# A change to a kernel

A Trainium2 kernel in raw Bass. Each change is traced through the code before it is run; then its result is given, and at the end why.

## The inputs

From the reference program:

~~~python
kernel_name = 'mk_cond_seq_d4_seqx_r4_3467d0'
~~~

The reference program's inputs, by name, type and shape:

~~~text
x: float32 [16, 256, 256]
cond_256: float32 [16, 64]
L0_cond_attn_gamma_w: float32 [256, 64]
L0_cond_attn_beta_w: float32 [256, 64]
L0_cond_W_q: float32 [256, 256]
L0_cond_W_k: float32 [256, 256]
L0_cond_W_v: float32 [256, 256]
L0_cond_W_o: float32 [256, 256]
L0_cond_attn_alpha_w: float32 [256, 64]
L0_cond_ffn_gamma_w: float32 [256, 64]
L0_cond_ffn_beta_w: float32 [256, 64]
L0_cond_gate_w: float32 [1024, 256]
L0_cond_hidden_w: float32 [1024, 256]
L0_cond_out_w: float32 [256, 1024]
L0_cond_out_b: float32 [256]
L0_cond_ffn_alpha_w: float32 [256, 64]
L1_cond_norm_w: float32 [256, 64]
L1_cond_up_w: float32 [2048, 256]
L1_cond_down_w: float32 [256, 1024]
L2_cond_Wd: float32 [128, 256]
L2_cond_bd: float32 [128]
L2_cond_Wu: float32 [256, 128]
L2_cond_bu: float32 [256]
L2_cond_Wdd: float32 [32768, 64]
L2_cond_bdd: float32 [32768]
L2_cond_Wdu: float32 [32768, 64]
L2_cond_bdu: float32 [32768]
L3_cond_weight: float32 [256]
L3_cond_bias: float32 [256]
L3_cond_lin_w: float32 [256, 64]
L3_cond_lin_b: float32 [256]
~~~

## The kernel

This version passes the check below. Parts that the changes do not touch are left out, as marked.

~~~python
from contextlib import ExitStack
import concourse.bass as bass
from concourse import mybir
F32 = mybir.dt.float32
F32R = mybir.dt.float32r
BF16 = mybir.dt.bfloat16
ALU = mybir.AluOpType
ACT = mybir.ActivationFunctionType
AX_X = mybir.AxisListType.X
P = 128
NB, T, D = 16, 256, 256
C = 64
# ... lines 13 to 24 left out
EPS_RMS, EPS_LN = 1e-6, 1e-5
A_GAMMA, A_BETA, NEG_ALPHA, F_GAMMA, F_BETA, F_ALPHA, ALPHA_B, L1_SCALE, OFFSET = range(9)
NPAR = 9
class Batch:
    def __init__(self, i, off=0):
        self.i, self.off = i, off
    def of(self, mul, add=0):
        return self.i * mul + (self.off * mul + add)
    def follows(self):
        return not isinstance(self.i, int) or self.i + self.off > 0
class Count:
    def __init__(self, sem, per=1):
        self.sem, self.per = sem, per
    def at(self, batch, k=None, back=0):
        return batch.of(self.per, (self.per if k is None else k) - back * self.per)
def known(eng, value):
    if not isinstance(value, int):
        eng.compute_val(value)
    return value
def build(nc, xT, condT, w_cond, w_qkvT, w_oT, w_ghT, w_outT, out_b, w_upT, w_downT,
          w_hyper, head_rows, adapt_w, adapt_b, bd, bu, ln_w, ln_b, lin_b, ident_in, out):
    with ExitStack() as ctx:
        def sb(name, shape, dt=F32, stack=ctx):
            return stack.enter_context(nc.sbuf_tensor(name, shape, dt))
        def sem(name, per=1):
            return Count(ctx.enter_context(nc.semaphore(name)), per)
        bank = [ctx.enter_context(nc.psum_tensor(f"bank{i}", [P, 512], F32)) for i in range(8)]
        def halves(i):
            return bank[i][:].rearrange("p (a n) -> p a n", a=2)
# ... lines 54 to 76 left out
        mean_w = sb("mean_w", [P, P])
# ... lines 78 to 83 left out
        eps_rms, eps_ln, idle, pool_idle = (columns[:, i:i + 1] for i in range(4))
# ... lines 85 to 89 left out
        h1 = sb("h1", [P, DC, T])
# ... lines 91 to 107 left out
        h2 = sb("h2", [P, DC, T])
# ... lines 109 to 138 left out
        h3 = sb("h3", [P, DC, T])
# ... lines 140 to 152 left out
        x3 = sb("x3", [P, DC, T])
        adapt = sb("adapt", [P, 512])
        adapt_h = sb("adapt_h", [P, T])
        xc = sb("xc", [P, DC, T])
        sq4 = adapt[:].rearrange("p (c t) -> p c t", c=DC)
        y4 = sb("y4", [P, T])
# ... lines 159 to 162 left out
        n1_act, n1_pe, n1_dve = sem("n1_act", 3), sem("n1_pe"), sem("n1_dve", 6)
        n2_act, n2_pe, n2_dve, n2_hi = sem("n2_act", 3), sem("n2_pe"), sem("n2_dve", 7), sem("n2_hi")
        n3_act, n3_pe, n3_dve, n3_hi = sem("n3_act", 3), sem("n3_pe"), sem("n3_dve", 7), sem("n3_hi")
        n4_act, n4_pe, n4_dve = sem("n4_act", 2), sem("n4_pe", 2), sem("n4_dve", 5)
        q_mm, k_mm, v_mm = sem("q_mm"), sem("k_mm"), sem("v_mm", TT)
        qk_hi, qk_lo, v_ready = sem("qk_hi", 2), sem("qk_lo", 2), sem("v_ready", 2)
        max_mm, max_red = sem("max_mm", 16), sem("max_red", 16)
        max_t, max_row = sem("max_t"), sem("max_row")
        s_mm, s_exp, pv_mm = sem("s_mm", 16), sem("s_exp", 16), sem("pv_mm", 4)
        den_act, o_dve = sem("den_act", 4), sem("o_dve", 16)
        wo_mm, x1_dve = sem("wo_mm"), sem("x1_dve", 2)
        g_mm, g_silu, g_dve, g_hi, g_lo = (sem(n, FC) for n in ("g_mm", "g_silu", "g_dve", "g_hi", "g_lo"))
        fo_mm, x2_dve = sem("fo_mm", FC), sem("x2_dve", 4)
        u_mm, u_gelu, u_dve = sem("u_mm", 8), sem("u_gelu", 8), sem("u_dve", 8)
        q_dve, qT_mm, qT_dve = sem("q_dve", 14), sem("qT_mm", 2), sem("qT_dve", 2)
# ... lines 178 to 183 stand in the diff
        down_in, cond_mm, cond_out, init_dma = sem("down_in"), sem("cond_mm"), sem("cond_out"), sem("init_dma")
        blank, consts, init_dve, init_pool = sem("blank"), sem("consts"), sem("init_dve"), sem("init_pool")
        par_ready = sem("par_ready")
        tanh_act, table, ternary, abs_mm = sem("tanh_act"), sem("table"), sem("ternary"), sem("abs_mm")
        w_hi, w_lo = sem("w_hi"), sem("w_lo")
        hyper_in = [sem(f"hyper_in{i}") for i in range(4)]
        hyper_mm, hyper_ev = sem("hyper_mm"), sem("hyper_ev")
        hyper_out = [sem(f"hyper_out{i}") for i in range(4)]
        TABLE = 9 + 3 * DC
        L0 = 6
        TERNARY = 4 + 3 * 4
        def rows(t):
            return t.rearrange("(c p) t -> p c t", p=P)
        def bat(b):
            return b.of(1)
        def batch_of(tensor, b):
            return tensor[bass.ds(bat(b), 1)].rearrange("o a b -> (o a) b")
        def whole(eng, run):
            run(Batch(0), None, None, Batch(1))
            run(Batch(1), Batch(0), None, Batch(2))
            run(Batch(2), Batch(1), Batch(0), Batch(3))
            with eng.Fori(3, NB - 1) as i:
                run(Batch(i), Batch(i, -1), Batch(i, -2), Batch(i, 1))
            run(Batch(NB - 1), Batch(NB - 2), Batch(NB - 3), None)
            run(None, Batch(NB - 1), Batch(NB - 2), None)
            run(None, None, Batch(NB - 1), None)
        def starts(b):
            return b is not None and not b.follows()
        with nc.Block() as block:
            @block.sync
            def _(sp):
                def load_x(b):
                    if b.follows():
                        sp.wait_ge(n1_dve.sem, n1_dve.at(b, back=1))
                    sp.dma_start(x_in[:], rows(batch_of(xT, b))).then_inc(x_in_dma.sem, 16)
                    sp.dma_start(par_a1[:].rearrange("p k c -> p (k c)"),
                                 batch_of(cond_dram, b)[:, A_GAMMA * DC:(A_BETA + 1) * DC]).then_inc(x_in_dma.sem, 16)
                def stack_qk(b):
                    for x, dram in enumerate((q_dram, k_dram)):
                        hi_value = known(sp, qk_hi.at(b, x + 1))
                        lo_value = known(sp, qk_lo.at(b, x + 1))
                        if b.follows():
                            left_value = known(sp, stack_dma.at(b, back=1))
# ... lines 227 to 243 left out
                    for a in range(2):
# ... lines 245 to 247 left out
                        for rows_at, part in ((even, 0), (odd, 0), (third, 1)):
                            src = k_dram[:, part].rearrange("(m a r) n -> a r m n", a=2, r=DH)[a]
                            to = k_stack[rows_at].rearrange("r (m a) n -> r a m n", a=2)[:, a]
                            sp.dma_start(to.bitcast(F32), src).then_inc(stack_dma.sem, 16)
# ... lines 252 to 260 left out
                def run(a, f, g, nxt):
                    if nxt:
                        load_x(nxt)
                    if a:
                        load_res(a)
                    if f:
                        if f.follows():
                            sp.wait_ge(n3_dve.sem, n3_dve.at(f, back=1))
# ... lines 269 to 297 left out
                    if nxt:
                        stack_qk(nxt)
# ... lines 300 to 302 left out
                for c in range(DC):
                    sp.dma_start(x_in[:, c, :], rows(batch_of(xT, Batch(0)))[:, c, :]).then_inc(x_in_dma.sem, 16)
# ... lines 305 to 324 left out
                sp.wait_ge(init_dma.sem, 32)
                stack_qk(Batch(0))
                sp.wait_ge(cond_out.sem, 16)
                whole(sp, run)
                sp.wait_ge(out_dma.sem, 16 * NB)
            @block.gpsimd
            def _(pool):
                def layer_out(b):
                    pool.wait_ge(adapt_dma.sem, adapt_dma.at(b))
                    pool.wait_ge(n4_dve.sem, n4_dve.at(b))
                    pool.tensor_tensor(xc[:], xc[:], y4[:].rearrange("p (o t) -> p o t", o=1).broadcast_to([P, DC, T]), ALU.mult)\
                        .then_inc(x5_pool.sem, 1)
                    pool.wait_ge(x5_pool.sem, x5_pool.at(b, 1))
                    pool.tensor_tensor(pool_idle, pool_idle, pool_idle, ALU.mult).then_inc(x5_pool.sem, 1)
# ... lines 339 to 347 stand in the diff
                            pool.tensor_tensor(act_lo[:, c % 3, :], act_f[:, c % 2, :], act_hi[:, c % 3, :].bitcast(F32),
                                               ALU.subtract).then_inc(g_lo.sem, 1)
                    if g:
                        if starts(g):
                            pool.wait_ge(table.sem, TABLE)
                            pool.wait_ge(consts.sem, 6)
# ... lines 354 to 359 stand in the diff
                        pool.wait_ge(hyper_mm.sem, n - 3)
                    pool.dma_start(hyper[:, n % 4, :], w_hyper[:, n * HYW:(n + 1) * HYW]).then_inc(hyper_in[n % 4].sem, 16)
                hyper_load(0)
                pool.memset(pool_idle, 0.0).then_inc(init_pool.sem, 1)
                pool.memset(k_stack[:].bitcast(F32), 0.0).then_inc(init_pool.sem, 1)
                for n in range(1, NHY):
                    hyper_load(n)
                    if L0 <= n < L0 + NRAW:
                        _, hi, lo = raw[n - L0]
                        pool.wait_ge(w_hi.sem, n - L0 + 1)
                        pool.tensor_tensor(lo, w_raw[:, n - L0, :], hi.bitcast(F32), ALU.subtract).then_inc(w_lo.sem, 1)
                whole(pool, run)
            @block.tensor
            def _(pe):
                def mean(at, src):
# ... lines 375 to 383 stand in the diff
                        pe.wait_ge(s_exp.sem, s_exp.at(b, back=1))
                    for x, done in ((0, q_mm), (1, k_mm)):
                        for t in range(2):
                            for c in range(DC):
                                mm = pe.matmul(halves(x)[:, t, :], w_qkv[:, c, x * D + t * P:x * D + (t + 1) * P], h1[:, c, :],
                                               start=(c == 0), stop=(c == DC - 1))
                        mm.then_inc(done.sem, 1)
                def project_v(b, t):
                    if t == 0 and b.follows():
                        pe.wait_ge(o_dve.sem, o_dve.at(b, 5, back=1))
                    for c in range(DC):
                        mm = pe.matmul(halves(2)[:, t, :], h1[:, c, t * P:(t + 1) * P], w_qkv[:, c, 2 * D:3 * D],
                                       start=(c == 0), stop=(c == DC - 1))
                    mm.then_inc(v_mm.sem, 1)
                def max_scores(b, n):
# ... lines 399 to 409 left out
                    pe.matmul(bank[n % 3][:], q_stack[:, pair, qt * P:(qt + 1) * P],
                              k_stack[:, 2 * pair:2 * pair + 2, :], start=True, stop=True).then_inc(max_mm.sem, 1)
                def max_turn(b):
                    pe.wait_ge(max_red.sem, max_red.at(b))
                    for t in range(TT):
                        mm = pe.transpose(bank[0][0:H, t * P:(t + 1) * P], neg_max[:, t].rearrange("p a m -> p (a m)"), ident[:])
                    mm.then_inc(max_t.sem, 1)
                def scores(b, h):
                    if h == 0:
                        pe.wait_ge(max_dma.sem, max_dma.at(b))
                        pe.wait_ge(max_row.sem, max_row.at(b))
                    if h >= 2:
                        pe.wait_ge(s_exp.sem, s_exp.at(b, h - 1))
                    for k in range(TT):
                        mm = pe.matmul(halves(h % 2)[:, k, :], k_stack[:, h, k * P:(k + 1) * P], q_stack[:, h // 2, :],
                                       start=True, stop=True)
                    mm.then_inc(s_mm.sem, 1)
                def attend(b, t):
                    pe.wait_ge(s_exp.sem, s_exp.at(b, 4 * t + 4))
                    pe.wait_ge(v_ready.sem, v_ready.at(b))
                    at = halves(2 + t // 2)
                    for k in range(TT):
                        for j in range(4):
                            mm = pe.matmul(at[32 * j:32 * j + 32, t % 2, :], v_aug[:, k, 4 * t + j, :], probs[:, (4 * t + j) % SLOTS, k, :],
                                           start=(k == 0), stop=(k == TT - 1), tile_position=(0, 32 * j))
                    mm.then_inc(pv_mm.sem, 1)
                def project(b):
                    pe.wait_ge(o_dve.sem, o_dve.at(b))
                    for m in range(DC):
                        for c in range(DC):
                            mm = pe.matmul(halves(3)[:, m, :], w_o[:, c, m * P:(m + 1) * P], o_norm[:, c, :],
# ... lines 441 to 450 stand in the diff
                        pe.wait_ge(n2_hi.sem, n2_hi.at(b))
                    if c >= 2:
                        pe.wait_ge(g_dve.sem, g_dve.at(b, c - 1))
                    at = halves(4 + c % 2)
                    for x in range(2):
                        n = 0
                        for w, h in ((gh_hi, h2_hi), (gh_lo, h2_hi), (gh_hi, h2_lo)):
                            for d in range(DC):
                                mm = pe.matmul(at[:, x, :], w[:, d, x * F + c * P:x * F + (c + 1) * P], h[:, d, :],
                                               start=(n == 0), stop=(n == 5))
                                n += 1
                    mm.then_inc(g_mm.sem, 1)
                def ffn_out(b, c):
                    pe.wait_ge(g_lo.sem, g_lo.at(b, c + 1))
                    if c == 0:
                        pe.wait_ge(x1_dve.sem, x1_dve.at(b))
                    for m in range(DC):
                        for n, (w, h) in enumerate(((fo_hi, act_hi), (fo_lo, act_hi), (fo_hi, act_lo))):
                            mm = pe.matmul(halves(3)[:, m, :], w[:, c, m * P:(m + 1) * P], h[:, c % 3, :],
                                           start=(c == 0 and m == 0 and n == 0), stop=(c == FC - 1 and n == 2),
# ... lines 471 to 487 stand in the diff
                    for x in range(2):
                        i = 0
                        for w, h in ((up_hi, h3_hi), (up_lo, h3_hi), (up_hi, h3_lo)):
                            for d in range(DC):
                                mm = pe.matmul(at[:, x, :], h[:, d, t * P:(t + 1) * P],
                                               w[:, d, x * F + c * UW:x * F + (c + 1) * UW], start=(i == 0), stop=(i == 5))
                                i += 1
                    mm.then_inc(u_mm.sem, 1)
                def q_turn(b, t):
                    pe.wait_ge(q_dve.sem, q_dve.at(b, 7 * t + 7))
                    at = bank[7 - t][:].bitcast(BF16).rearrange("p (c n) -> p c n", n=P)
                    if t == 1:
                        pe.wait_ge(u_dve.sem, u_dve.at(b))
# ... lines 501 to 503 left out
                def mlp_down(b, t):
                    pe.wait_ge(u_dve.sem, u_dve.at(b))
                    pe.wait_ge(qT_dve.sem, qT_dve.at(b))
                    for c in range(FC):
                        mm = pe.matmul(halves(7)[:, t, :], q_T[:, t, c, :], down[:, c, :], start=(c == 0), stop=(c == FC - 1))
                    mm.then_inc(d_mm.sem, 1)
                def y_turn(b):
                    pe.wait_ge(y_dve.sem, y_dve.at(b))
                    for m in range(DC):
                        for t in range(TT):
                            mm = pe.transpose(halves(6)[:, m, t * P:(t + 1) * P], mlp_y[:, t, m * P:(m + 1) * P], ident[:])
                    mm.then_inc(yT_mm.sem, 1)
                def adapter_down(b):
                    pe.wait_ge(adapt_w_ready.sem, adapt_w_ready.at(b))
                    pe.wait_ge(x3_dve.sem, x3_dve.at(b))
                    for c in range(DC):
                        mm = pe.matmul(bank[7][:, 0:T], adapt[:, c * BN:(c + 1) * BN], x3[:, c, :], start=(c == 0), stop=(c == DC - 1))
                    mm.then_inc(ad_mm.sem, 1)
                def adapter_up(b):
                    pe.wait_ge(ad_h.sem, ad_h.at(b))
# ... lines 524 to 535 stand in the diff
                        pe.wait_ge(hyper_ev.sem, n - 1)
                    for j in range(4):
                        mm = pe.matmul(bank[6 + n % 2][32 * j:32 * j + 32, :], cond_t[:],
                                       hyper[:, n % 4, j * 512:(j + 1) * 512], start=True, stop=True,
                                       tile_position=(0, 32 * j))
                    mm.then_inc(hyper_mm.sem, 1)
                def run(a, f, g, nxt):
                    if starts(f):
                        pe.wait_ge(abs_mm.sem, 1)
                        pe.wait_ge(ternary.sem, TERNARY)
                        pe.wait_ge(w_hi.sem, NRAW)
                        pe.wait_ge(w_lo.sem, NRAW)
                        pe.wait_ge(hyper_ev.sem, NHY)
# ... lines 549 to 554 stand in the diff
                        if g and c == 6:
                            q_turn(g, 1)
                        if a and c < FC:
                            max_scores(a, 2 * c)
                            max_scores(a, 2 * c + 1)
                        if a and c == FC:
                            if starts(a):
                                pe.wait_ge(small_in.sem, 16 * 6)
                            max_turn(a)
                        if nxt and c == FC:
                            if f:
                                pe.wait_ge(g_dve.sem, g_dve.at(f, 7))
                            norm_a(nxt)
                        if f and c >= 2:
                            ffn_out(f, c - 2)
                        if starts(a) and c in (1, 3, 5, 7):
                            hyper_product(4 + c // 2)
                    if starts(a):
                        hyper_product(8)
                    if g:
                        mlp_down(g, 0)
                    if a:
                        scores(a, 0)
# ... lines 578 to 588 stand in the diff
                        if a:
                            if t < 3:
                                scores(a, 4 * t + 4)
                                scores(a, 4 * t + 5)
                            if t == 2 and f:
                                pe.wait_ge(x2_dve.sem, x2_dve.at(f, DC))
                            attend(a, t)
                            if t < 3:
                                scores(a, 4 * t + 6)
                                scores(a, 4 * t + 7)
                        if starts(a):
                            hyper_product(9 + t)
# ... lines 601 to 630 stand in the diff
                        mm = pe.matmul(bank[5][:, (m * DC + c) * NB:(m * DC + c + 1) * NB],
                                       cond_w[:, m * D + c * P:m * D + (c + 1) * P], cond_t[0:C, 0:NB],
                                       start=True, stop=True)
                mm.then_inc(cond_mm.sem, 1)
                for n in range(1):
                    hyper_product(n)
                pe.wait_ge(qkv_in.sem, 16)
                project_qk(Batch(0))
                project_v(Batch(0), 0)
                project_v(Batch(0), 1)
                for n in range(1, 4):
                    hyper_product(n)
                pe.wait_ge(table.sem, TABLE - 1)
                pe.wait_ge(ternary.sem, 1)
                pe.matmul(bank[5][:, 0:1], ones[:], w_abs, start=True, stop=True).then_inc(abs_mm.sem, 1)
                whole(pe, run)
            @block.scalar
            def _(act):
                def square(dst, src, count):
                    act.activation(dst, src, ACT.Square).then_inc(count.sem, 1)
                def guess(y, bank_n, eps, count, b, k):
                    act.activation(y[:], bank[bank_n][:, 0:T], ACT.Ln, bias=eps).then_inc(count.sem, 1)
                    act.wait_ge(count.sem, count.at(b, k))
                    act.activation(y[:], y[:], ACT.Exp, scale=-0.5).then_inc(count.sem, 1)
                def square_a(b):
# ... lines 656 to 658 left out
                    square(h1[:], x_in[:], n1_act)
                def guess_a(b):
                    act.wait_ge(n1_pe.sem, n1_pe.at(b))
                    if b.follows():
                        act.wait_ge(n1_dve.sem, n1_dve.at(b, back=1))
                    guess(y1, 4, eps_rms, n1_act, b, 2)
                def split_qk(b):
                    if b.follows():
                        act.wait_ge(pv_mm.sem, pv_mm.at(b, back=1))
                    for x, done in ((0, q_mm), (1, k_mm)):
                        act.wait_ge(done.sem, done.at(b))
                        act.activation(qk_split[:, x, :, 0, :], halves(x), ACT.Copy).then_inc(qk_hi.sem, 1)
                def copy_v(b):
                    act.wait_ge(v_mm.sem, v_mm.at(b))
                    to = v_aug[:].rearrange("p k h w -> p (k h) w").rearrange("p (c a j) w -> p c a j w", a=2, j=4)
                    at = bank[2][:].rearrange("p (c a j r) -> p c a j r", a=2, j=4, r=DH)
                    for a in range(2):
                        act.activation(to[:, :, a, :, DH * a:DH * (a + 1)], at[:, :, a], ACT.Copy).then_inc(v_ready.sem, 1)
                def max_row_out(b):
# ... lines 678 to 680 left out
                    act.activation(max_rows, bank[0][0:H, 0:T], ACT.Copy).then_inc(max_row.sem, 1)
                def exps(b, h):
# ... lines 683 to 687 left out
                    act.activation(probs[:, h % SLOTS], halves(h % 2), ACT.Exp, scale=float(H / D) ** 0.5).then_inc(s_exp.sem, 1)
                def den_guess(b, u):
                    act.wait_ge(o_dve.sem, o_dve.at(b, 8 * u + 3))
                    act.activation(den_y[:], den[:], ACT.Ln).then_inc(den_act.sem, 1)
                    act.wait_ge(den_act.sem, den_act.at(b, 2 * u + 1))
                    act.activation(den_y[:], den_y[:], ACT.Exp, scale=-1.0).then_inc(den_act.sem, 1)
                def square_f(b):
# ... lines 695 to 698 left out
                    square(h2[:], x1[:], n2_act)
                def guess_f(b):
                    act.wait_ge(n2_pe.sem, n2_pe.at(b))
                    guess(y2, 4, eps_rms, n2_act, b, 2)
                def hi_f(b):
# ... lines 704 to 706 left out
                    act.activation(h2_hi[:], h2[:], ACT.Copy).then_inc(n2_hi.sem, 1)
                def silu(b, c):
# ... lines 709 to 711 left out
                    act.activation(silu_g[:, c % 2, :], halves(4 + c % 2)[:, 0, :], ACT.Silu).then_inc(g_silu.sem, 1)
# ... lines 713 to 717 left out
                def square_g(b):
                    act.wait_ge(x2_dve.sem, x2_dve.at(b))
                    if b.follows():
                        act.wait_ge(n3_hi.sem, n3_hi.at(b, back=1))
                        act.wait_ge(n3_dve.sem, n3_dve.at(b, back=1))
                    square(h3[:], x2_new[:], n3_act)
                def guess_g(b):
                    act.wait_ge(n3_pe.sem, n3_pe.at(b))
                    guess(y3, 5, eps_rms, n3_act, b, 2)
# ... lines 727 to 731 left out
                def hi_g(b):
                    act.wait_ge(n3_dve.sem, n3_dve.at(b, 6))
                    if b.follows():
                        act.wait_ge(u_mm.sem, u_mm.at(b, back=1))
                    act.activation(h3_hi[:], h3[:], ACT.Copy).then_inc(n3_hi.sem, 1)
                def gelu(b, n):
                    act.wait_ge(u_mm.sem, u_mm.at(b, n + 1))
                    if b.follows() or n > 1:
                        act.wait_ge(u_dve.sem, u_dve.at(b, n - 1))
                    act.activation(gelu_g[:, n % 2, :], halves(7 - n % 2)[:, 1, :], ACT.Gelu).then_inc(u_gelu.sem, 1)
                def square_x(b):
                    act.wait_ge(n4_dve.sem, n4_dve.at(b, 2))
                    square(sq4, xc[:], n4_act)
                def guess_x(b):
# ... lines 746 to 752 stand in the diff
                    act.wait_ge(hyper_mm.sem, n + 1)
                    if n >= 4:
                        act.wait_ge(hyper_out[n % 4].sem, 16 * (n // 4))
                    act.activation(hyper_s[:, n % 4, :], bank[6 + n % 2][:], ACT.Copy, scale=0.1).then_inc(hyper_ev.sem, 1)
                    act.wait_ge(hyper_ev.sem, n + 1)
                    act.dma_start(delta_dram[4 * n:4 * n + 4].rearrange("g r n -> (g r) n"), hyper_s[:, n % 4, :])\
                        .then_inc(hyper_out[n % 4].sem, 16)
                def raw_load(n):
                    src, dst = raw[n][0], w_raw[:, n, :]
                    if len(src.shape) == 3:
                        dst = dst.rearrange("p (c n) -> p c n", n=D)
                    act.dma_start(dst, src).then_inc(raw_in[n].sem, 16)
                def high_part(n):
                    act.wait_ge(raw_in[n].sem, 16)
# ... lines 767 to 770 left out
                def run(a, f, g, nxt):
# ... lines 772 to 784 left out
                    for c in range(FC + 1):
                        if f and c < FC:
                            silu(f, c)
                        if nxt and c == 1:
                            square_a(nxt)
# ... lines 790 to 794 left out
                    if nxt:
                        guess_a(nxt)
# ... lines 797 to 818 left out
                    if nxt:
                        split_qk(nxt)
# ... lines 821 to 836 left out
                    for n in range(8):
                        if f:
                            gelu(f, n)
                        if nxt and n == 1:
                            copy_v(nxt)
# ... lines 842 to 845 left out
                square(h1[:], x_in[:], n1_act)
                act.wait_ge(consts.sem, 4)
                guess_a(Batch(0))
                act.wait_ge(cond_mm.sem, 1)
                act.wait_ge(vec_in.sem, 64)
                for c in range(DC):
                    act.activation(tanh_t[:, c, :], bank[5][:, (14 + c) * NB:(15 + c) * NB], ACT.Tanh,
                                   bias=lin_b_c[:, c:c + 1]).then_inc(tanh_act.sem, 1)
                act.preload_act_table_set("natural_log_exp_and_others")
                for n in range(1):
                    hyper_out_piece(n)
                raw_load(0)
                raw_load(1)
                split_qk(Batch(0))
                act.wait_ge(init_dve.sem, 4)
                copy_v(Batch(0))
                hyper_out_piece(1)
                high_part(0)
                hyper_out_piece(2)
                high_part(1)
                hyper_out_piece(3)
# ... lines 867 to 874 stand in the diff
                    dve.wait_ge(count.sem, count.at(b, k + 2))
                    dve.scalar_tensor_tensor(y[:], v, 3.0, y[:], ALU.subtract, ALU.mult).then_inc(count.sem, 1)
                    dve.wait_ge(count.sem, count.at(b, k + 3))
                def wide(y):
                    return y[:].rearrange("p (o t) -> p o t", o=1).broadcast_to([P, DC, T])
                def norm_a(b):
                    dve.wait_ge(n1_act.sem, n1_act.at(b))
                    newton(b, y1, 4, EPS_RMS, n1_dve, 0)
                    dve.tensor_tensor(h1[:], x_in[:], wide(y1), ALU.mult).then_inc(n1_dve.sem, 1)
                    dve.wait_ge(n1_dve.sem, n1_dve.at(b, 4))
                    for c in range(DC):
                        dve.tensor_scalar(h1[:, c, :], h1[:, c, :], par_a1[:, 0, c:c + 1], par_a1[:, 1, c:c + 1],
                                          ALU.mult, ALU.add).then_inc(n1_dve.sem, 1)
                def low_qk(b):
                    for x in range(2):
                        dve.wait_ge(qk_hi.sem, qk_hi.at(b, x + 1))
                        dve.tensor_tensor(qk_split[:, x, :, 1, :], halves(x), qk_split[:, x, :, 0, :].bitcast(F32), ALU.subtract)\
                            .then_inc(qk_lo.sem, 1)
                def row_max(b, n):
# ... lines 894 to 898 left out
                    dve.tensor_reduce(neg_max[:, qt, :, pair:pair + 1].rearrange("p a o -> p (a o)"), halves(n % 3), AX_X, ALU.max,
                                      negate=True).then_inc(max_red.sem, 1)
                def normalise(b, u):
                    k = 8 * u
                    even, odd = rows_of[:, 0:1], rows_of[:, 1:2]
                    tile, num = halves(2 + u), o_norm[:, u, :]
# ... lines 905 to 912 left out
                    dve.scalar_tensor_tensor(den_raw[:], tile[:, 1, :], even, den_raw[:], ALU.mult, ALU.add).then_inc(o_dve.sem, 1)
# ... lines 914 to 918 left out
                    dve.scalar_tensor_tensor(num, tile[:, 1, :], odd, num, ALU.mult, ALU.add).then_inc(o_dve.sem, 1)
# ... lines 920 to 928 left out
                def residual_1(b):
# ... lines 930 to 933 left out
                    for c in range(DC):
                        dve.scalar_tensor_tensor(x1[:, c, :], halves(3)[:, c, :], par_a2[:, 0, c:c + 1], x_res[:, c, :],
                                                 ALU.mult, ALU.add).then_inc(x1_dve.sem, 1)
                def norm_f(b):
                    dve.wait_ge(n2_act.sem, n2_act.at(b))
                    newton(b, y2, 4, EPS_RMS, n2_dve, 0)
                def scaled_f(b):
                    dve.tensor_tensor(h2[:], x1[:], wide(y2), ALU.mult).then_inc(n2_dve.sem, 1)
                    dve.wait_ge(n2_dve.sem, n2_dve.at(b, 4))
                    for c in range(DC):
                        dve.tensor_scalar(h2[:, c, :], h2[:, c, :], par_a2[:, 1, c:c + 1], par_a2[:, 2, c:c + 1],
                                          ALU.mult, ALU.add).then_inc(n2_dve.sem, 1)
                def low_f(b):
# ... lines 947 to 949 left out
                    dve.tensor_tensor(h2_lo[:], h2[:], h2_hi[:].bitcast(F32), ALU.subtract).then_inc(n2_dve.sem, 1)
                def gated(b, c):
# ... lines 952 to 954 left out
                    dve.tensor_tensor(act_f[:, c % 2, :], halves(4 + c % 2)[:, 1, :], silu_g[:, c % 2, :], ALU.mult)\
                        .then_inc(g_dve.sem, 1)
                def residual_2(b):
                    dve.wait_ge(fo_mm.sem, fo_mm.at(b))
                    dve.wait_ge(par_f_dma.sem, par_f_dma.at(b))
                    if b.follows():
                        dve.wait_ge(x2_cp.sem, x2_cp.at(b, back=1))
                        dve.wait_ge(n3_dve.sem, n3_dve.at(b, back=1))
                    for c in range(DC):
                        dve.tensor_scalar(x2_new[:, c, :], halves(3)[:, c, :], par_f[:, 0, c:c + 1], par_f[:, 1, c:c + 1],
                                          ALU.mult, ALU.add).then_inc(x2_dve.sem, 1)
                    dve.wait_ge(x2_dve.sem, x2_dve.at(b, 2))
                    for c in range(DC):
                        dve.tensor_tensor(x2_new[:, c, :], x2_new[:, c, :], x1[:, c, :], ALU.add).then_inc(x2_dve.sem, 1)
                def norm_g(b):
                    dve.wait_ge(n3_act.sem, n3_act.at(b))
                    newton(b, y3, 5, EPS_RMS, n3_dve, 0)
                    dve.tensor_tensor(h3[:], x2_new[:], wide(y3), ALU.mult).then_inc(n3_dve.sem, 1)
                    dve.wait_ge(n3_dve.sem, n3_dve.at(b, 4))
                    for c in range(DC):
                        dve.tensor_scalar(h3[:, c, :], h3[:, c, :], par_f[:, 2, c:c + 1], None, ALU.mult)\
                            .then_inc(n3_dve.sem, 1)
                def low_g(b):
# ... lines 978 to 980 left out
                    dve.tensor_tensor(h3_lo[:], h3[:], h3_hi[:].bitcast(F32), ALU.subtract).then_inc(n3_dve.sem, 1)
                def gated_u(b, n):
# ... lines 983 to 986 left out
                    dve.tensor_tensor(act_u[:, t, c * UW:(c + 1) * UW], halves(7 - n % 2)[:, 0, :], gelu_g[:, n % 2, :],
# ... lines 988 to 1004 left out
                def quantise_round(b, t):
                    m, k = slice(t, t + 1), 7 * t
                    dve.wait_ge(q_dve.sem, q_dve.at(b, k + 5))
                    dve.tensor_scalar(act_u[:, t], act_u[:, t], q_scale[:, m], MAGIC, ALU.mult, ALU.add).then_inc(q_dve.sem, 1)
# ... lines 1009 to 1016 left out
                def q_turned(b, t):
# ... lines 1018 to 1020 left out
                    dve.tensor_scalar(q_T[:, t].rearrange("p c n -> p (c n)"), bank[7 - t][:].bitcast(BF16), -128.0, None, ALU.max)\
                        .then_inc(qT_dve.sem, 1)
                def scaled_y(b):
# ... lines 1024 to 1026 left out
                    for t in range(TT):
                        dve.tensor_scalar(mlp_y[:, t, :], halves(7)[:, t, :], q_back[:, t:t + 1], None, ALU.mult)\
                            .then_inc(y_dve.sem, 1)
                def residual_3(b):
                    dve.wait_ge(yT_mm.sem, yT_mm.at(b))
                    dve.wait_ge(x2_cp.sem, x2_cp.at(b))
                    if b.follows():
                        dve.wait_ge(n4_dve.sem, n4_dve.at(b, 2, back=1))
                    dve.tensor_tensor(x3[:], halves(6), x2[:], ALU.add).then_inc(x3_dve.sem, 1)
                def relu(b):
                    dve.wait_ge(ad_mm.sem, ad_mm.at(b))
                    if b.follows():
                        dve.wait_ge(au_mm.sem, au_mm.at(b, back=1))
                    dve.tensor_scalar(adapt_h[:], bank[7][:, 0:T], bd_c[:], 0.0, ALU.add, ALU.max).then_inc(ad_h.sem, 1)
                def residual_4(b):
                    dve.wait_ge(au_mm.sem, au_mm.at(b))
                    for c in range(DC):
                        dve.scalar_tensor_tensor(x3[:, c, :], halves(6)[:, c, :], bu_c[:, c:c + 1], x3[:, c, :], ALU.add, ALU.add)\
                            .then_inc(x4_dve.sem, 1)
                def centre(b):
# ... lines 1047 to 1058 stand in the diff
                        dve.wait_ge(ternary.sem, TERNARY)
                    for c in range(FC):
                        if f and c < FC - 1:
                            gated(f, c)
                        if a:
                            row_max(a, 2 * c)
                        if f and c == FC - 1:
                            gated(f, c)
                        if a:
                            row_max(a, 2 * c + 1)
                        if g and 1 <= c <= 4:
                            quantise[c - 1](g, 1)
                        if g and c == 2:
                            q_turned(g, 0)
# ... lines 1073 to 1078 left out
                    if nxt:
                        norm_a(nxt)
# ... lines 1081 to 1098 left out
                    if nxt:
                        low_qk(nxt)
# ... lines 1101 to 1104 left out
                    if a:
                        norm_f(a)
# ... lines 1107 to 1116 left out
                dve.memset(mean_w[:], 1.0 / D).then_inc(consts.sem, 1)
                dve.memset(ones[:], 1.0).then_inc(consts.sem, 1)
                dve.memset(eps_rms, EPS_RMS).then_inc(consts.sem, 1)
                dve.memset(eps_ln, EPS_LN).then_inc(consts.sem, 1)
# ... lines 1121 to 1127 left out
                src = bank[5][:, 0:16 * NB].rearrange("p (m c b) -> p m c b", m=8, c=DC)
# ... lines 1129 to 1134 left out
                dve.tensor_scalar(par[:, L1_SCALE], src[:, 6], 1.0, -0.5, ALU.add, ALU.mult).then_inc(table.sem, 1)
                dve.tensor_copy(par[:, F_ALPHA], src[:, 5]).then_inc(table.sem, 1)
                for c in range(DC):
                    dve.tensor_scalar(tanh_t[:, c, :], tanh_t[:, c, :], ln_b_c[:, c:c + 1], ln_w_c[:, c:c + 1],
                                      ALU.add, ALU.mult).then_inc(table.sem, 1)
                dve.wait_ge(table.sem, 7 + DC)
                for c in range(DC):
                    dve.tensor_scalar(par[:, ALPHA_B, c, :], par[:, F_ALPHA, c, :], out_b_c[:, c:c + 1], None,
                                      ALU.mult).then_inc(table.sem, 1)
                    dve.tensor_scalar(par[:, OFFSET, c, :], tanh_t[:, c, :], ln_b_c[:, c:c + 1], None, ALU.add)\
# ... lines 1145 to 1149 left out
                norm_a(Batch(0))
                low_qk(Batch(0))
                dve.wait_ge(small_in.sem, 16 * 6)
                dve.wait_ge(table.sem, TABLE - 1)
                dve.scalar_tensor_tensor(adapt_base[:], adapt_bias[:], 0.1, adapt_base[:], ALU.mult, ALU.add)\
# ... lines 1155 to 1158 left out
                dve.tensor_reduce(w_abs, w_down, AX_X, ALU.add, apply_absolute_value=True).then_inc(ternary.sem, 1)
                dve.wait_ge(abs_mm.sem, 1)
                dve.tensor_scalar(w_mean, bank[5][:, 0:1], 1.0 / (F * D), 1e-5, ALU.mult, ALU.max).then_inc(ternary.sem, 1)
# ... lines 1162 to 1168 left out
                for n in range(4):
                    part = slice(512 * n, 512 * (n + 1))
                    dve.wait_ge(ternary.sem, 4 + 3 * n)
                    dve.tensor_scalar(w_part[:], w_down[:, part], w_rec, MAGIC, ALU.mult, ALU.add).then_inc(ternary.sem, 1)
# ... lines 1173 to 1219 left out
~~~

## The check

Each version is built for the chip and then run in the instruction-level simulator with its race detector on. The run must end, and the outputs must be finite and agree with the reference within bounds. A version can fail by a data race, a semaphore race, a deadlock, NaN or inf, wrong values, a read of memory that it has not written, or a refusal by the build. The simulator fills memory that was never written with NaN and refuses most reads of bytes that still belong to an earlier tile.

## Change 1, to the kernel above

~~~diff
--- before.py
+++ after.py
@@ -178,6 +178,7 @@
         d_mm, y_dve, yT_mm, x3_dve, x2_cp = sem("d_mm", TT), sem("y_dve", 2), sem("yT_mm"), sem("x3_dve"), sem("x2_cp")
         adapt_w_ready, ad_mm, ad_h, au_mm, x4_dve = (sem("adapt_w_ready"), sem("ad_mm"), sem("ad_h"), sem("au_mm"),
                                                      sem("x4_dve", 2))
+        n1_sum, n2_sum, n3_sum, n4_sum = sem("n1_sum"), sem("n2_sum"), sem("n3_sum"), sem("n4_sum", 2)
         y4_ln, x5_pool = sem("y4_ln"), sem("x5_pool", 4)
         cond_in, vec_in, small_in, qkv_in, wo_in = sem("cond_in"), sem("vec_in"), sem("small_in"), sem("qkv_in"), sem("wo_in")
         raw_in = [sem(f"raw_in{i}") for i in range(NRAW)]
@@ -339,9 +340,18 @@
                     for c in range(DC):
                         pool.tensor_scalar(xc[:, c, :], xc[:, c, :], neg_w2[:, c:c + 1], par_g[:, c:c + 1], ALU.mult, ALU.add)\
                             .then_inc(x5_pool.sem, 1)
+                def fold(to, chunks, done):
+                    pool.tensor_tensor(to, chunks[:, 0, :], chunks[:, 1, :], ALU.add).then_inc(done.sem, 1)
+                def fold_a(b):
+                    pool.wait_ge(n1_act.sem, n1_act.at(b, 1))
+                    fold(h1[:, 0, :], h1, n1_sum)
                 def run(a, f, g, nxt):
+                    if nxt and not f:
+                        fold_a(nxt)
                     if f:
                         for c in range(FC):
+                            if nxt and c == 4:
+                                fold_a(nxt)
                             pool.wait_ge(g_hi.sem, g_hi.at(f, c + 1))
                             if f.follows() or c > 2:
                                 pool.wait_ge(fo_mm.sem, fo_mm.at(f, c - 2))
@@ -354,6 +364,18 @@
                             pool.wait_ge(init_pool.sem, 1)
                         pool.wait_ge(adapt_dma.sem, adapt_dma.at(g))
                         pool.tensor_tensor(adapt[:], adapt[:], adapt_base[:], ALU.add).then_inc(adapt_w_ready.sem, 1)
+                    if f:
+                        pool.wait_ge(n3_act.sem, n3_act.at(f, 1))
+                        fold(h3[:, 0, :], h3, n3_sum)
+                    if g:
+                        pool.wait_ge(x4_dve.sem, x4_dve.at(g))
+                        fold(adapt_h[:], x3, n4_sum)
+                        pool.wait_ge(n4_act.sem, n4_act.at(g, 1))
+                        fold(sq4[:, 0, :], sq4, n4_sum)
+                    if a:
+                        pool.wait_ge(n2_act.sem, n2_act.at(a, 1))
+                        fold(h2[:, 0, :], h2, n2_sum)
+                    if g:
                         layer_out(g)
                 def hyper_load(n):
                     if n >= 4:
@@ -375,9 +397,11 @@
                     for c in range(DC):
                         mm = pe.matmul(at, mean_w[:], src[:, c, :], start=(c == 0), stop=(c == DC - 1))
                     return mm
+                def folded_mean(at, total):
+                    return pe.matmul(at, mean_w[:], total, start=True, stop=True)
                 def norm_a(b):
-                    pe.wait_ge(n1_act.sem, n1_act.at(b, 1))
-                    mean(bank[4][:, 0:T], h1).then_inc(n1_pe.sem, 1)
+                    pe.wait_ge(n1_sum.sem, n1_sum.at(b, back=1))
+                    folded_mean(bank[4][:, 0:T], h1[:, 0, :]).then_inc(n1_pe.sem, 1)
                 def project_qk(b):
                     pe.wait_ge(n1_dve.sem, n1_dve.at(b))
                     if b.follows():
@@ -441,10 +465,10 @@
                                            start=(c == 0), stop=(c == DC - 1))
                     mm.then_inc(wo_mm.sem, 1)
                 def norm_f(b):
-                    pe.wait_ge(n2_act.sem, n2_act.at(b, 1))
+                    pe.wait_ge(n2_sum.sem, n2_sum.at(b))
                     if b.follows():
                         pe.wait_ge(g_dve.sem, g_dve.at(b, back=1))
-                    mean(bank[4][:, 0:T], h2[:]).then_inc(n2_pe.sem, 1)
+                    folded_mean(bank[4][:, 0:T], h2[:, 0, :]).then_inc(n2_pe.sem, 1)
                 def gate(b, c):
                     if c == 0:
                         pe.wait_ge(n2_dve.sem, n2_dve.at(b))
@@ -471,17 +495,13 @@
                                            skip_group_check=True)
                     mm.then_inc(fo_mm.sem, 1)
                 def norm_g(b):
-                    pe.wait_ge(n3_act.sem, n3_act.at(b, 1))
-                    mean(bank[5][:, 0:T], h3[:]).then_inc(n3_pe.sem, 1)
+                    pe.wait_ge(n3_sum.sem, n3_sum.at(b))
+                    folded_mean(bank[5][:, 0:T], h3[:, 0, :]).then_inc(n3_pe.sem, 1)
                 def up(b, n):
                     t, c = n // UC, n % UC
                     if n == 0:
                         pe.wait_ge(n3_dve.sem, n3_dve.at(b))
                         pe.wait_ge(n3_hi.sem, n3_hi.at(b))
-                        if b.follows():
-                            pe.wait_ge(n4_dve.sem, n4_dve.at(b, 2, back=1))
-                    if n == 1 and b.follows():
-                        pe.wait_ge(n4_dve.sem, n4_dve.at(b, 5, back=1))
                     if n >= 2:
                         pe.wait_ge(u_dve.sem, u_dve.at(b, n - 1))
                     at = halves(7 - n % 2)
@@ -524,12 +544,14 @@
                     for m in range(DC):
                         mm = pe.matmul(halves(6)[:, m, :], adapt[:, 256 + m * P:256 + (m + 1) * P], adapt_h[:], start=True, stop=True)
                     mm.then_inc(au_mm.sem, 1)
-                def ln_mean(b):
-                    pe.wait_ge(x4_dve.sem, x4_dve.at(b))
-                    mean(bank[7][:, 0:T], x3).then_inc(n4_pe.sem, 1)
+                def ln_mean(b, f):
+                    if f:
+                        pe.wait_ge(n3_dve.sem, n3_dve.at(f, 3))
+                    pe.wait_ge(n4_sum.sem, n4_sum.at(b, 1))
+                    folded_mean(halves(5)[:, 0, :], adapt_h[:]).then_inc(n4_pe.sem, 1)
                 def ln_var(b):
-                    pe.wait_ge(n4_act.sem, n4_act.at(b, 1))
-                    mean(bank[6][:, 0:T], sq4).then_inc(n4_pe.sem, 1)
+                    pe.wait_ge(n4_sum.sem, n4_sum.at(b))
+                    folded_mean(halves(5)[:, 1, :], sq4[:, 0, :]).then_inc(n4_pe.sem, 1)
                 def hyper_product(n):
                     pe.wait_ge(hyper_in[n % 4].sem, 16 * (n // 4 + 1))
                     if n >= 2:
@@ -549,6 +571,8 @@
                         pe.wait_ge(small_in.sem, 16 * 6)
                     for c in range(FC + 2):
                         if f and c < FC:
+                            if c == 1 and g and g.follows():
+                                pe.wait_ge(n4_dve.sem, n4_dve.at(g, back=1))
                             gate(f, c)
                         if g and c == 1:
                             q_turn(g, 0)
@@ -578,11 +602,11 @@
                         scores(a, 1)
                     if g:
                         mlp_down(g, 1)
+                    if a:
+                        scores(a, 2)
+                        scores(a, 3)
                     if f:
                         norm_g(f)
-                    if a:
-                        scores(a, 2)
-                        scores(a, 3)
                     for t in range(4):
                         if g and t < 3:
                             (y_turn, adapter_down, adapter_up)[t](g)
@@ -601,30 +625,31 @@
                     if nxt:
                         project_qk(nxt)
                     if g:
-                        ln_mean(g)
+                        ln_mean(g, f)
                     if starts(a):
                         hyper_product(13)
                     if a:
                         if starts(a):
                             pe.wait_ge(wo_in.sem, 16)
                         project(a)
-                    if g:
-                        ln_var(g)
                     if nxt:
                         project_v(nxt, 0)
                     if starts(a):
                         hyper_product(14)
-                    if a:
-                        norm_f(a)
+                    if g:
+                        ln_var(g)
                     if nxt:
                         project_v(nxt, 1)
+                    if a:
+                        norm_f(a)
                     if starts(a):
                         hyper_product(15)
                     if f:
                         for n in range(8):
                             up(f, n)
                 pe.wait_ge(consts.sem, 4)
-                norm_a(Batch(0))
+                pe.wait_ge(n1_act.sem, 1)
+                mean(bank[4][:, 0:T], h1).then_inc(n1_pe.sem, 1)
                 pe.wait_ge(cond_in.sem, 48)
                 for m in range(8):
                     for c in range(DC):
@@ -746,7 +771,7 @@
                     act.wait_ge(n4_pe.sem, n4_pe.at(b))
                     if b.follows():
                         act.wait_ge(x5_pool.sem, x5_pool.at(b, 1, back=1))
-                    act.activation(y4[:], bank[6][:, 0:T], ACT.Ln, bias=eps_ln).then_inc(y4_ln.sem, 1)
+                    act.activation(y4[:], halves(5)[:, 1, :], ACT.Ln, bias=eps_ln).then_inc(y4_ln.sem, 1)
                     act.wait_ge(y4_ln.sem, y4_ln.at(b))
                     act.activation(y4[:], y4[:], ACT.Exp, scale=-0.5).then_inc(n4_act.sem, 1)
                 def hyper_out_piece(n):
@@ -867,8 +892,8 @@
                 whole(act, run)
             @block.vector
             def _(dve):
-                def newton(b, y, n, eps, count, k):
-                    v = bank[n][:, 0:T]
+                def newton(b, y, n, eps, count, k, half=0):
+                    v = halves(n)[:, half, :]
                     dve.scalar_tensor_tensor(v, v, eps, y[:], ALU.add, ALU.mult).then_inc(count.sem, 1)
                     dve.wait_ge(count.sem, count.at(b, k + 1))
                     dve.tensor_tensor(v, v, y[:], ALU.mult).then_inc(count.sem, 1)
@@ -1047,12 +1072,12 @@
                     dve.wait_ge(n4_pe.sem, n4_pe.at(b, 1))
                     if b.follows():
                         dve.wait_ge(out_dma.sem, out_dma.at(b, back=1))
-                    m = bank[7][:, 0:T]
+                    m = halves(5)[:, 0, :]
                     for c in range(DC):
                         dve.tensor_tensor(xc[:, c, :], x3[:, c, :], m, ALU.subtract).then_inc(n4_dve.sem, 1)
                 def layer_norm(b):
                     dve.wait_ge(n4_act.sem, n4_act.at(b))
-                    newton(b, y4, 6, EPS_LN, n4_dve, 2)
+                    newton(b, y4, 5, EPS_LN, n4_dve, 2, half=1)
                 def run(a, f, g, nxt):
                     if starts(f):
                         dve.wait_ge(consts.sem, 6)
~~~

### Trace

1. The hunks in order:
 - Semaphores `n1_sum`, `n2_sum`, `n3_sum` (per 1) and `n4_sum` (per 2) are new.
 - Pool gains `fold` and `fold_a`. `fold_a(nxt)` runs at the head of `run` without `f`, otherwise at c = 4.
 - Pool then folds h3(f), x3(g) into `adapt_h`, `sq4`(g) and h2(a), ahead of `layer_out(g)`.
 - PE `norm_a`, `norm_f` and `norm_g` become one matmul each on chunk 0 (banks 4, 4, 5).
 - `up` loses two `n4_dve` waits.
 - `ln_mean` and `ln_var` move from banks 7 and 6 to the halves of bank 5. `ln_mean` also waits on `n3_dve`.
 - `gate` at c = 1 gets an `n4_dve` wait.
 - PE order changes: scores 2 and 3 go before `norm_g`, `ln_var` after `project_v(nxt, 0)`, `norm_f` after `project_v(nxt, 1)`. The prologue inlines the old mean.
 - ACT `guess_x`, DVE `newton`, `centre` and `layer_norm` use bank 5.

2. Is `n1_sum.at(b, back=1)` off by one? `at` gives b + 1 - 1 = b. Batch 0 has no fold, since the prologue uses `mean(..., h1)` after `n1_act` >= 1. Batch 1's fold brings the count to 1 and the wait asks 1. Batch 15's is the 15th fold and the wait asks 15. The last three runs have no `nxt` and no fold. The offset is right.

3. Other counts. `n2_sum.at(b)` and `n3_sum.at(b)` ask b + 1: for batch 0 one fold each, in runs 0 and 1. `n4_sum.at(g, 1)` is 2g + 1 and `at(g)` is 2g + 2, and pool increments in the order x3, then `sq4`. For g = 15 these are 31 and 32. Only pool increments each, so no different increment can meet a wait.

4. In-place folds. `fold(h1[:, 0, :], h1, n1_sum)` reads both chunks and overwrites chunk 0 after `n1_act.at(b, 1)`. Is the second chunk or the squared value needed later? DVE rewrites all of h1 from `x_in` after `n1_act.at(b)`. That count needs the guess, which needs `n1_pe`, which follows the fold. h2 and h3 follow the same chain: `tensor_tensor(h2[:], x1[:], ...)` and `tensor_tensor(h3[:], x2_new[:], ...)`. `sq4` is only reduced afterwards. All operands are SBUF with equal [128, 256] shapes, so the Trainium skill's bar on GpSimd touching PSUM is not met. Each core works on its own partitions.

5. `adapt_h` is now also the x3 sum. Could pool overwrite it while `adapter_up` reads it? Pool waits `x4_dve.at(g)`, and `residual_4` waits `au_mm.at(b)`, so the matmuls are finished. Could the next `relu` overwrite the sum before `ln_mean` reads it? `relu` names only `au_mm` of the previous batch. However, DVE's `centre(b-1)` already waited `n4_pe.at(b-1, 1)`. In addition `relu(b)` waits `ad_mm`, issued after `ln_mean(b-1)`, and the Trainium skill states that matmuls complete in program order. Closed.

6. Arithmetic: `mean_w` holds 1/D, and the matmul sums partitions of chunk 0 + chunk 1. That equals the old two-matmul accumulation up to rounding.

7. Bank 5 within a run. `norm_g(f)` writes half 0, ACT reads it, and DVE's `newton` makes three increments. `ln_mean` waits `n3_dve.at(f, 3)`, exactly after the third, so no reader remains. `centre` reads half 0. Can `ln_var` write half 1 of the same bank meanwhile? It waits `n4_sum.at(b)`, from a fold after `n4_act.at(g, 1)`, from `square_x` after `n4_dve.at(b, 2)`, which is both `centre` operations. No collision. The start flag of `ln_var` clears bits only, and no group is open. ACT's Ln follows `n4_pe.at(b)` and DVE's newton follows `n4_act.at(b)`.

8. Bank 5 across runs. The next PE writer is `gate(f, 1)`, which now waits `n4_dve.at(g, back=1)` = 5g, all five of batch g - 1. In run(2, 1, 0) no earlier LN exists. In the loop `follows()` is true for symbolic batches. Run(None, 15, 14) waits for batch 13. The last run has `f` = None and no gate. There `ln_mean(15)` writes bank 5 after `n4_sum` 31. Pool reaches that fold only after `layer_out(14)`, which waited `n4_dve.at(14)`. Ordered.

9. Removed `up` waits. Bank 7 before `up(f, 0)`: `adapter_down`'s output is read by `relu`, and `adapter_up` waits `ad_h`. Bank 6 before `up(f, 1)`: `residual_4` reads it. `ln_mean(g)` precedes `up` and waits for a fold made after `x4_dve.at(g)`. Both banks are free of readers, and LN no longer uses them.

10. Bank 4 with the moved `norm_f(a)`. The last users are `norm_a(nxt)`'s guess and newton. `project_qk(nxt)` earlier waited `n1_dve.at(nxt)`. The gates of f are covered by `g_dve.at(b, back=1)`.

11. Deadlock, pool side. At c = 4 with `f`, `fold_a` needs `square_a(nxt)`, which ACT issues after `silu(f, 1)`. Pool has consumed `g_hi` up to 4 by then. PE needs the fold at c = FC = 8, while the last `fo_mm` pool needed before it is 1, from c = 2. No cycle. In run 0, `fold_a(1)` waits for `square_a(1)`, which has no gate before it.

12. Deadlock, LN side. `ln_var` needs `square_x`, `centre`, then `ln_mean`, all earlier. `norm_f(a)` needs pool past the `sq4` fold, itself satisfied before `ln_var`. `square_f` needs `project(a)`, which PE issues before `ln_var`. Either order of `square_x` and `square_f` on ACT is therefore satisfied. `guess_f` needs only PE's later `norm_f`. `layer_out(g)` sits behind the h2(a) fold, and nothing printed makes that fold need it.

13. Deadlock, moved scores. `scores(a, 3)` needs `s_exp.at(a, 2)`, now before `norm_g(f)`. If ACT issued `guess_g(f)` before `exps(a, 1)`, a cycle would arise. Likewise `ln_mean`'s wait on `n3_dve` needs DVE's `norm_g(f)` ahead of `centre(g)`. The ACT and DVE bodies at those places are left out, so neither order can be read. PE still issues `norm_g` well before `ln_mean`, as it did before, which fits `norm_g` ahead of `centre`.

14. Reuse of x3. `residual_3` waits `n4_dve.at(b, 2, back=1)`, and that count follows `n4_pe`, which follows pool's fold read. `adapt`'s next load lines are left out. The last reader of `sq4` is still PE's `ln_var`, and pool's fold precedes it, so a guard that covered the old reader covers both.

15. Weighing. No printed line shows a fault. The riskiest new access is the LN pair in bank 5 against the next run's `gate(f, 1)`, closed by `n4_dve.at(g, back=1)`; next is `adapt_h` reuse, closed by `n4_pe.at(b, 1)`. The residual risk is a cycle through the unseen ACT order of step 13. The forecast is a pass.

Verdict before the run: it passes the check (chance of passing: 83 in 100).

### Result

The version deadlocked.

~~~text
DeadlockException: Deadlock detected!
simulate(): machine quiescent with 21 timeline(s) still parked — deadlock:
  core 0 I-111: parked on SemWait { wait: SyncWait { sync_type: semaphore, id: 125, ant_name: Some("qk_hi"), wait_mode: sem_ge_imm, wait_value: Some(3), wait_reg: None }, receive_overhead_ns: 0 }
  core 0 I-3382: parked on SemWait { wait: SyncWait { sync_type: semaphore, id: 109, ant_name: Some("n1_pe"), wait_mode: sem_ge_imm, wait_value: Some(2), wait_reg: None }, receive_overhead_ns: 4 }
  core 0 I-427: parked on SemWait { wait: SyncWait { sync_type: semaphore, id: 197, ant_name: Some("hyper_mm"), wait_mode: sem_ge_imm, wait_value: Some(9), wait_reg: None }, receive_overhead_ns: 8 }
  core 0 I-4507: parked on SemWait { wait: SyncWait { sync_type: semaphore, id: 108, ant_name: Some("n1_act"), wait_mode: sem_ge_imm, wait_value: Some(6), wait_reg: None }, receive_overhead_ns: 7 }
[cut]
~~~

## Trying a fix

Step 11 overlooked Pool's prologue. `hyper_load(n)` waits for `n - 3`, so Pool, parked on `hyper_mm` >= 9, is before load 12. Product 8 makes the ninth increment, and PE issues it after run 0's c loop. Inside that loop, at c = FC, changed `norm_a(Batch(1))` now waits for `n1_sum` 1. Its `fold_a` sits in `whole(pool, run)`, behind loads 12 to 15: a cycle. ACT's `n1_pe` 2, DVE's `n1_act` 6 and SP's `qk_hi` 3 follow from it. The fold must precede load 12's wait. There its input is available: ACT is parked in `guess_a(1)`, after `square_a(1)` brought `n1_act` to 4. `fold_h2` needs no such move: the last load needs `hyper_mm` 12, and product 11 precedes `norm_f(0)`.

~~~diff
--- before.py
+++ after.py
@@ -347,6 +347,4 @@
                     fold(h1[:, 0, :], h1, n1_sum)
                 def run(a, f, g, nxt):
-                    if nxt and not f:
-                        fold_a(nxt)
                     if f:
                         for c in range(FC):
@@ -386,4 +384,6 @@
                 pool.memset(k_stack[:].bitcast(F32), 0.0).then_inc(init_pool.sem, 1)
                 for n in range(1, NHY):
+                    if n == 12:
+                        fold_a(Batch(1))
                     hyper_load(n)
                     if L0 <= n < L0 + NRAW:
~~~

Pool folds batch 1 as soon as `n1_act` reaches 4, so `norm_a(Batch(1))` passes, product 8 follows and load 12 is released. The fold remains the first of fifteen, so every `n1_sum` count holds. The new wait delays only loads that already wait for product 8. The remaining risk is a cycle this one hid: a late `w_hi` before Pool's h2 fold, or step 13's unseen ACT order around `scores(a, 3)`. Chance of passing: 80 in 100.

The patched version passed the check.

The pass confirms that Pool can fold batch 1 before load 12, and that no second cycle appeared in the check; the version was not run on a chip. The patch cures the fault, keeps every fold, and only moves batch 1's fold, with its `n1_act` wait, ahead of load 12.

Corrections: no `fold_h2` exists; the line is `fold(h2[:, 0, :], h2, n2_sum)`. The try's "delays only loads" says too much: product 8 is behind `norm_a(Batch(1))`, which needs the fold, so the moved wait holds back nothing that load 12's own wait would not.

## Why change 1 failed

The deciding rule is in the code: each engine works through its queue in order, so an increment placed behind a wait cannot help to meet that wait. The old `norm_a` was protected because it waited for `n1_act.at(b, 1)`, an ACT increment that does not pass through Pool's queue. The Trainium skill's page on debugging hangs names an unsatisfiable set of semaphore waits as a cause, so a chip would hang too (not run).

The trace in hindsight. Step 11 went wrong. It closed run 0 with "`fold_a(1)` waits for `square_a(1)`, which has no gate before it". That checked what the fold waits for, but not whether Pool could reach it past the loop before `whole(pool, run)`. PE's prologue issues products 0 to 3, and `if starts(a) and c in (1, 3, 5, 7)` yields four more. Counting 4 + 4 = 8 against n - 3 = 9 at n = 12 would have shown the stop.

Step 11's finding for the fold at c = 4 stands.

Step 2's offset is right, and the patched version keeps it, but an offset says nothing of reach. Step 15's "No printed line shows a fault" was false, since the wait in `hyper_load`, the order of Pool's prologue and PE's products are all printed. It also ranked the wrong residual risk: the unseen ACT order of step 13 caused no deadlock in the patched version's run.

To carry over. When a change makes one engine wait for work newly placed on another, count that other engine's whole prologue up to the new instruction, and check that none of its waits needs something the waiting engine issues later. Do this for the first trip as well as the steady loop.
